# A change to a kernel

A Trainium2 kernel in raw Bass. Each change is traced through the code before it is run; then its result is given, and at the end why.

## The inputs

From the reference program:

~~~python
kernel_name = 'mk_xattn_ffn_d1_seqx_r8_068f8f'
~~~

The reference program's inputs, by name, type and shape:

~~~text
x: float32 [8, 128, 512]
ctx_4096: float32 [8, 128, 512]
L0_xattn_Wq: float32 [512, 4096]
L0_xattn_Wk: float32 [512, 512]
L0_xattn_Wv: float32 [512, 512]
L0_xattn_Wo: float32 [4096, 512]
L0_ffn_w_gate: float32 [1376, 512]
L0_ffn_w_up: float32 [1376, 512]
L0_ffn_w_down: float32 [512, 1376]
~~~

## The kernel

This version passes the check below. Parts that the changes do not touch are left out, as marked.

~~~python
from contextlib import ExitStack
import concourse.bass as bass
from concourse import mybir
F32 = mybir.dt.float32
F16 = mybir.dt.float16
I32 = mybir.dt.int32
ALU = mybir.AluOpType
ACT = mybir.ActivationFunctionType
AX = mybir.AxisListType
P = 128
B, T, H = 8, 128, 512
TOK = B * T
HC = H // P
NG, GH, D = 4, 8, 128
FF = 1376
FT = -(-FF // P)
BLK = 32
QUADS = 16
UNITS = 3 * FT
X_SCALE = 2.0 ** 6
W_SCALE = 2.0 ** 10
QKV_SCALE = 2.0 ** 6
P_SCALE = 2.0 ** 12
PROJ_OUT = QKV_SCALE / (X_SCALE * W_SCALE)
HEAD_OUT = QKV_SCALE / (P_SCALE * QKV_SCALE)
WO_OUT = 1.0 / (QKV_SCALE * W_SCALE)
SCORE = float(D) ** -0.5 / QKV_SCALE ** 2
QMAX = 65535.0
ROUND1 = 1.5 * 2.0 ** 23
SIG_STEPS = 65536.0
WMAX = 7.0
KB = 256
AHEAD = 2
Q_AHEAD = 6
STEPS = NG * QUADS
LATE = STEPS - Q_AHEAD
P_ACT = range(5, 10)
OQ_PIECES = [(0, 0, 2), (0, 2, 5), (0, 5, FT)] + [(b, *span) for b in range(1, B) for span in ((0, 5), (5, FT))]
X2_AT = {60: (0, 1), 61: (2, 3), 62: (4, 5), 63: (6,)}
EARLY = 4
SLOT_OF = (5, 9, 13, 25)
WO_AT = (1, 2, 3, 4, 5, 6, 13, 14)
WQ_AT = (7, 8, 8, 9, 10, 10, 11, 11)
def units_at(t, stage):
    n = t - stage
    return (EARLY + n // 2,) if n >= 0 and n % 2 == 0 and EARLY + n // 2 < UNITS else ()
def units_in(slot, stage):
    return tuple(v for v, s in enumerate(SLOT_OF) if s + stage == slot)
def wo_at(t):
    g, k = t // QUADS, t % QUADS
    return tuple((g + 1) * GH + j for j in range(GH) if WO_AT[j] == k and g < NG - 1)
def wq_at(t):
    g, k = t // QUADS, t % QUADS
    return tuple((g + 1) * GH + j for j in range(GH) if WQ_AT[j] == k and g < NG - 1)
def build(nc, x, ctx_t, wq, wk, wv, wo, w_units, w_ready, out):
    stack = ExitStack()
    with stack:
        arena = stack.enter_context(nc.sbuf_tensor("arena", [P, 204 * KB], F32))
        def f32(kb, n):
            return arena[:, kb * KB:kb * KB + n]
        def f16(kb, n):
            return arena[:, kb * KB:kb * KB + n // 2].bitcast(F16)
        def small(name, shape, dt=F32):
            return stack.enter_context(nc.sbuf_tensor(name, shape, dt))
        def sem(name):
            return stack.enter_context(nc.semaphore(name))
        src_t = f16(0, 6 * 8192).rearrange("p (s r c t) -> p s r c t", s=6, r=2, c=HC)
        kv = f16(0, 5 * 8192).rearrange("p (s r t) -> p s r t", s=5, r=4)
        kv5 = f16(0, 5 * 8192).rearrange("p (s r u t) -> p s r u t", s=5, r=4, u=2)
        wq_s = f16(96, 8192).rearrange("p (r c n) -> p r c n", r=2, c=HC)
        wo_s = f16(112, 16384).rearrange("p (b r h n) -> p b r h n", b=2, r=2, h=GH)
# ... lines 72 to 82 left out
        ctx_raw = f32(144, 4096).rearrange("p (c t) -> p c t", c=HC)
        xln = f32(144, 4096).rearrange("p (b h) -> p b h", b=B)
        wkv_raw = f32(96, 4096).rearrange("p (m c n) -> p m c n", m=2, c=HC)
        wkv_s = f16(128, 8192).rearrange("p (m r c n) -> p m r c n", m=2, r=2, c=HC)
# ... lines 87 to 104 left out
        bn = small("bn", [P, B, 6])
        mv = small("mv", [P, B, 2])
        veps = small("veps", [P, B])
        rstd = small("rstd", [P, B])
        amax = small("amax", [P, 2, 16])
        wscale = small("wscale", [P, 2, 16])
# ... lines 111 to 119 left out
        QX, QG, QU, QP, QO = range(5)
        psum = stack.enter_context(nc.psum_tensor("bank", [P, 8, 512], F32))
        banks = [psum[:, i, :] for i in range(8)]
        SC, OB, YB, QB, WB = 0, 4, 5, 6, 7
# ... lines 124 to 131 left out
        ident_set, mhalf_set, stats_set, warm_set = sem("ident_set"), sem("mhalf_set"), sem("stats_set"), sem("warm_set")
        src_hi, src_lo = sem("src_hi"), sem("src_lo")
        wk_hi, wk_lo, wv_hi, wv_lo = sem("wk_hi"), sem("wk_lo"), sem("wv_hi"), sem("wv_lo")
        kv_mm, kv_hi, kv_free = sem("kv_mm"), sem("kv_hi"), sem("kv_free")
        xt_mm, xt_hi, xt_free = sem("xt_mm"), sem("xt_hi"), sem("xt_free")
        ln_stat, ln_mv = sem("ln_stat"), sem("ln_mv")
        ln_var, ln_rstd, ln_out = sem("ln_var"), sem("ln_rstd"), sem("ln_out")
        wq_hi, wq_lo, wo_hi, wo_lo = sem("wq_hi"), sem("wq_lo"), sem("wo_hi"), sem("wo_lo")
        nraw_out = sem("nraw_out")
# ... lines 141 to 143 left out
        wo_mm, y_add = sem("wo_mm"), sem("y_add")
        q_mm, q_hi, q_lo = sem("q_mm"), sem("q_hi"), sem("q_lo")
        amax_out, wscale_fl, wscale_out, w_norm, w_clip, w_round, w_dq, w_hi, w_lo = (
            sem(n) for n in ("amax_out", "wscale_fl", "wscale_out", "w_norm", "w_clip", "w_round", "w_dq", "w_hi", "w_lo"))
        ln2_stat, ln2_mv, ln2_var, ln2_rstd, ln2_out = (sem(n) for n in ("ln2_stat", "ln2_mv", "ln2_var", "ln2_rstd", "ln2_out"))
# ... lines 149 to 172 left out
        def _(sp):
# ... lines 174 to 179 left out
            def load_wq(n):
                if n >= 2:
                    sp.wait_ge(wq_lo, n - 1)
                sp.dma_start(wq_raw[:, n % 2], wq_d[:, :, n * D:(n + 1) * D]).then_inc(wq_loaded[n % 2], 16)
            def load_wo(n):
                if n >= 2:
                    sp.wait_ge(wo_lo, n - 1)
                sp.dma_start(wo_raw[:, n % 2], wo[n * D:(n + 1) * D, :]).then_inc(wo_loaded[n % 2], 16)
            def load_unit(v):
                if v >= 1:
                    sp.wait_ge(w_norm, v)
                sp.dma_start(f_raw, units_d[:, v, :]).then_inc(f_loaded, 16)
            def store_unit(v):
                sp.wait_ge(w_lo, v + 1)
                sp.dma_start(ready_d[:, v, :], f_out[:, v % 2].rearrange("p r n -> p (r n)")).then_inc(w_stored[v % 2], 16)
            def turn_p(t):
                sp.wait_ge(p_lo, t + 1)
                sp.dma_start_transpose(pt_s[:, t % 2].rearrange("p r c (h t) -> p (r c h) t", h=4),
                                       p_16[:, t % 2].rearrange("p r n -> p (r n)")).then_inc(pt_loaded[t % 2], 16)
            def load_turned(dst, u, loaded):
                sp.dma_start_transpose(dst.rearrange("p r (c n) -> p (r c) n", n=P), w_ready[u]).then_inc(loaded, 16)
# ... lines 201 to 214 left out
            for t in range(STEPS):
# ... lines 216 to 232 left out
                if t == STEPS - QUADS + 1:
                    sp.wait_ge(pv_mm, STEPS - QUADS)
                    for j, s in enumerate(w_stored):
                        sp.wait_ge(s, 16 * ((2 * FT + 1 - j) // 2))
# ... lines 237 to 240 left out
            for j, s in enumerate(w_stored):
                sp.wait_ge(s, 16 * ((UNITS + 1 - j) // 2))
            sp.wait_ge(wo_mm, STEPS)
            for u in range(FT):
                load_turned(wd_s[:, u], 2 * FT + u, wd_loaded)
# ... lines 246 to 250 left out
        def _(pe):
            def three(bank, a, b, chunks, start=True, stop=True):
                last = None
                for c in range(chunks):
                    for n, (i, j) in enumerate(((0, 0), (0, 1), (1, 0))):
                        last = nc.tensor.matmul(bank, a(i, c), b(j, c), start=start and c == 0 and n == 0,
                                                stop=stop and c == chunks - 1 and n == 2)
                return last
            def k_tile(slot, n, half, g):
                pe.wait_ge(kv_free, n)
                three(banks[g][:, :], lambda r, c: wkv_s[:, 0, r, c, g * D:(g + 1) * D],
                      lambda r, c: src_t[:, slot, r, c, half * 512:(half + 1) * 512], HC).then_inc(kv_mm, 1)
            def v_tile(slot, n, tile, j):
                pe.wait_ge(kv_free, n)
                three(banks[j][:, :], lambda r, c: src_t[:, slot, r, c, tile * P:(tile + 1) * P],
                      lambda r, c: wkv_s[:, 1, r, c, :], HC).then_inc(kv_mm, 1)
            def transpose_x(b):
                pe.wait_ge(ln_out, b + 1)
                pe.wait_ge(xt_free, b + 1)
                for c in range(HC):
                    mm = nc.tensor.transpose(banks[4 + b % 4][:, c * P:(c + 1) * P], xln[:, b, c * P:(c + 1) * P], ident[:, :])
                mm.then_inc(xt_mm, 1)
            def keep_warm(n):
                for _ in range(n):
                    nc.tensor.matmul(banks[OB][:, :], warm[:, 0:P], warm[:, :], start=True, stop=True)
            pe.wait_ge(warm_set, 1)
            keep_warm(8)
            pe.wait_ge(kv_free, NG)
            for c in range(HC):
                pe.wait_ge(wk_lo, c + 1)
                pe.wait_ge(src_lo, c + 1)
                for g in range(NG):
                    for n, (i, j) in enumerate(((0, 0), (0, 1), (1, 0))):
                        mm = nc.tensor.matmul(banks[g][:, :], wkv_s[:, 0, i, c, g * D:(g + 1) * D], src_t[:, 0, j, c, 0:512],
                                              start=c == 0 and n == 0, stop=c == HC - 1 and n == 2)
                    if c == HC - 1:
                        mm.then_inc(kv_mm, 1)
# ... lines 288 to 298 left out
            for i in range(2):
                pe.wait_ge(xt_free, i * 4 + 8)
                for g in range(NG):
                    k_tile(5, i * 4 + 16 + g + 1, i, g)
            def q_head(f, i):
                h, pair = 2 * (f % 4) + i, f % QUADS // 4
                return three(banks[QB + f % 2][:, i * 256:i * 256 + 256],
                             lambda r, c: wq_s[:, r, c, h * D:(h + 1) * D],
                             lambda r, c: src_t[:, 5, r, c, pair * 256:(pair + 1) * 256], HC)
            def q_first(f):
                if f % QUADS < 4:
                    pe.wait_ge(wq_lo, f // QUADS * GH + 2 * (f % QUADS) + 2)
                if f >= 2:
                    pe.wait_ge(q_lo, f - 1)
                q_head(f, 0)
            def q_second(f):
                q_head(f, 1).then_inc(q_mm, 1)
            def scores(t):
                g, k = t // QUADS, t % QUADS
                b, hq, buf = k // 2, k % 2, t // 4 % 2
                if t % 4 < 2:
                    pe.wait_ge(q_lo, t + 2 + t % 4)
                for j in range(2):
                    if t >= 2:
                        pe.wait_ge(exp_out, 4 * t - 6 + 2 * j)
                    for hh in (2 * j, 2 * j + 1):
                        h = hq * 4 + hh
                        o = banks[SC + 2 * (t % 2) + j][:, (hh % 2) * 256:(hh % 2) * 256 + 256].rearrange("p (u t) -> p u t", u=2)
                        for n, (i, r) in enumerate(((0, 0), (0, 1), (1, 0))):
                            mm = nc.tensor.matmul(o, q_s[:, buf, i, h, (b % 2) * P:(b % 2) * P + P],
                                                  kv5[:, g + 1, r, :, b * P:(b + 1) * P], start=n == 0, stop=n == 2)
                mm.then_inc(sc_mm, 1)
            def head_out(t):
                g, b = t // QUADS, t % QUADS // 2
                pe.wait_ge(pt_loaded[t % 2], 16 * (t // 2 + 1))
                for c in range(2):
                    for n, (i, r) in enumerate(((0, 0), (0, 1), (1, 0))):
                        mm = nc.tensor.matmul(banks[OB][:, :], kv[:, g + 1, 2 + i, (c * B + b) * P:(c * B + b + 1) * P],
                                              pt_s[:, t % 2, r, c, :], start=c == 0 and n == 0, stop=c == 1 and n == 2)
                mm.then_inc(pv_mm, 1)
            def project(t):
                par, hq = t // QUADS % 2, t % 2
                if t % QUADS == 0:
                    pe.wait_ge(wo_lo, t // QUADS * GH + GH)
                if hq == 0 and t >= 2:
                    pe.wait_ge(y_add, t // 2)
                pe.wait_ge(o_hi, t + 1)
                for hh in range(4):
                    for r in range(2):
                        nc.tensor.matmul(banks[YB][:, :], o_s[:, 0, hh * P:(hh + 1) * P], wo_s[:, par, r, hq * 4 + hh, :],
                                         start=hq == 0 and hh == 0 and r == 0, stop=False)
                pe.wait_ge(o_lo, t + 1)
                for hh in range(4):
                    mm = nc.tensor.matmul(banks[YB][:, :], o_s[:, 1, hh * P:(hh + 1) * P], wo_s[:, par, 0, hq * 4 + hh, :],
                                          start=False, stop=hq == 1 and hh == 3)
                mm.then_inc(wo_mm, 1)
            def transpose_x2(b):
                pe.wait_ge(ln2_out, b + 1)
                if b >= 2:
                    pe.wait_ge(x2_copied, b - 1)
                for c in range(HC):
                    mm = nc.tensor.transpose(banks[QB + b % 2][:, c * P:(c + 1) * P], xln2[:, b, c * P:(c + 1) * P], ident[:, :])
                mm.then_inc(x2_mm, 1)
            pe.wait_ge(xt_free, 12)
            pe.wait_ge(kv_free, 28)
            for f in range(4):
                q_first(f)
                q_second(f)
                if f == 1:
                    scores(0)
                if f == 3:
                    scores(1)
            for i in range(B):
                if i >= 2:
                    pe.wait_ge(kv_free, 27 + i)
                three(banks[OB + i % 2][:, :], lambda r, c: src_t[:, 5, r, c, i * P:(i + 1) * P],
                      lambda r, c: wkv_s[:, 1, r, c, :], HC).then_inc(kv_mm, 1)
            for f in range(4, Q_AHEAD):
                q_first(f)
                q_second(f)
            pe.wait_ge(kv_free, 36)
            for t in range(STEPS):
                f = t + Q_AHEAD
                if t + AHEAD < STEPS:
                    scores(t + AHEAD)
                for b in X2_AT.get(t, ()):
                    transpose_x2(b)
                if t >= 1:
                    project(t - 1)
                if f < STEPS:
                    q_first(f)
                head_out(t)
                if f < STEPS:
                    q_second(f)
            project(STEPS - 1)
            keep_warm(12)
            transpose_x2(B - 1)
            pe.wait_ge(worst_out, 1)
            nc.tensor.transpose(banks[SC][0:2, 0:P], worst[:, 0, :], ident[:, :]).then_inc(x_turned, 1)
            pe.wait_ge(ones_set, 1)
            pe.wait_ge(x_diag, 1)
            nc.tensor.matmul(banks[SC + 1][:, 0:2], ones[0:2, :], x_worst[0:2, 1:3], start=True, stop=True).then_inc(x_spread, 1)
            keep_warm(12)
            def ffn_part(m, th, t, c):
                for n, (i, j) in enumerate(((0, 0), (0, 1), (1, 0))):
                    mm = nc.tensor.matmul(banks[t % 4][:, :], wgu[:, m * FT + t, i, c * P:(c + 1) * P],
                                          xq[:, j, c, th * 512:(th + 1) * 512],
                                          start=c == 0 and n == 0, stop=c == HC - 1 and n == 2)
                return mm
            def ffn_tiles(m, th, first, mm_sem, free_sem):
                for t in range(first, FT):
                    pe.wait_ge(free_sem, th * FT + t + 1)
                    for c in range(HC):
                        mm = ffn_part(m, th, t, c)
                    mm.then_inc(mm_sem, 1)
            pe.wait_ge(wg_loaded, 16 * FT)
            for c in range(HC):
                pe.wait_ge(xq_lo, c + 1)
                for t in range(3):
                    mm = ffn_part(0, 0, t, c)
                    if c == HC - 1:
                        mm.then_inc(g_mm, 1)
            for c in range(HC):
                mm = ffn_part(0, 0, 3, c)
            mm.then_inc(g_mm, 1)
# ... lines 424 to 442 left out
            for b in range(B):
                if b >= 4:
                    pe.wait_ge(y_ready, b - 3)
                for t in range(FT):
                    for i, (batch, first, end) in enumerate(OQ_PIECES):
                        if batch == b and first == t:
                            pe.wait_ge(oq_lo, i + 1)
                    for m, (h, r) in enumerate(((0, 0), (0, 1), (1, 0))):
                        mm = nc.tensor.matmul(banks[b % 4][:, :], oq[:, h, t, b * P:(b + 1) * P], wd_s[:, t, r, :],
                                              start=t == 0 and m == 0, stop=t == FT - 1 and m == 2)
                mm.then_inc(d_mm, 1)
        @block.scalar
        def _(act):
            def hi(dst, src, scale):
                return nc.scalar.activation(dst, src, ACT.Copy, scale=scale)
            def wq_upper(n):
                act.wait_ge(wq_loaded[n % 2], 16 * (n // 2 + 1))
                hi(wq_s[:, 0, :, n % GH * D:(n % GH + 1) * D], wq_raw[:, n % 2], W_SCALE).then_inc(wq_hi, 1)
            def wo_upper(n):
                act.wait_ge(wo_loaded[n % 2], 16 * (n // 2 + 1))
                hi(wo_s[:, n // GH % 2, 0, n % GH, :], wo_raw[:, n % 2], W_SCALE).then_inc(wo_hi, 1)
            def unit_hi(v):
                act.wait_ge(w_dq, v + 1)
                if v >= 2:
                    act.wait_ge(w_stored[v % 2], 16 * (v // 2))
                hi(f_out[:, v % 2, 0], f_w[:, v % 2], W_SCALE).then_inc(w_hi, 1)
            def k_hi(n, src, half, g, bank):
                act.wait_ge(kv_mm, n)
                at = half * 512 + src * TOK
                hi(kv[:, 1 + g, 0, at:at + 512], banks[bank][:, :], PROJ_OUT).then_inc(kv_hi, 1)
            def v_hi(n, col, bank):
                act.wait_ge(kv_mm, n)
                hi(kv[:, 1:5, 2, col:col + P], banks[bank][:, :].rearrange("p (g d) -> p g d", g=NG), PROJ_OUT).then_inc(kv_hi, 1)
            def xt_upper(b):
                act.wait_ge(xt_mm, b + 1)
                hi(src_t[:, 5, 0, :, b * P:(b + 1) * P], banks[4 + b % 4][:, :].rearrange("p (c t) -> p c t", c=HC),
                   X_SCALE).then_inc(xt_hi, 1)
            def q_upper(f):
                act.wait_ge(q_mm, f + 1)
                head = 2 * (f % 4)
                hi(q_s[:, f // 4 % 2, 0, head:head + 2, :], banks[QB + f % 2][:, :].rearrange("p (h t) -> p h t", h=2),
                   PROJ_OUT).then_inc(q_hi, 1)
            def exps(t):
                if t >= 2:
                    act.wait_ge(p_lo, t - 1)
                act.wait_ge(max_out, t + 1)
                for hh in range(4):
                    bank = banks[SC + 2 * (t % 2) + hh // 2]
                    nc.scalar.activation(p_s[:, t % 2, :, hh, :],
                                         bank[:, (hh % 2) * 256:(hh % 2) * 256 + 256].rearrange("p (c t) -> p c t", c=2), ACT.Exp,
                                         bias=nmax[:, hh:hh + 1], scale=SCORE,
                                         accum_out=psums[:, t % 2, hh:hh + 1]).then_inc(exp_out, 1)
            def p_upper(t):
                act.wait_ge(norm_out, t + 1)
                hi(p_16[:, t % 2, 0, :], p_s[:, t % 2].rearrange("p c h t -> p (c h t)"), 1.0).then_inc(p_hi, 1)
            def copy_x2(b):
                act.wait_ge(x2_mm, b + 1)
                nc.scalar.activation(x2t[:, :, b * P:(b + 1) * P], banks[QB + b % 2][:, :].rearrange("p (c t) -> p c t", c=HC),
                                     ACT.Copy, scale=1.0).then_inc(x2_copied, 1)
            for c in range(HC):
                act.wait_ge(wk_loaded[c], 16)
                hi(wkv_s[:, 0, 0, c], wkv_raw[:, 0, c], W_SCALE).then_inc(wk_hi, 1)
                act.wait_ge(ctx_loaded[c], 16)
                hi(src_t[:, 0, 0, c, 0:512], ctx_raw[:, c, 0:512], X_SCALE).then_inc(src_hi, 1)
            act.wait_ge(ctx_loaded[HC], 16)
            hi(src_t[:, 0, 0, :, 512:TOK], ctx_raw[:, :, 512:TOK], X_SCALE).then_inc(src_hi, 1)
            act.wait_ge(wv_loaded, 16)
            hi(wkv_s[:, 1, 0], wkv_raw[:, 1], W_SCALE).then_inc(wv_hi, 1)
            for slot in range(32):
                if slot == 24:
                    q_upper(0)
                    q_upper(1)
                    exps(0)
                    q_upper(2)
                    q_upper(3)
                    exps(1)
                if slot < 8:
                    k_hi(slot + 1, 0, slot // 4, slot % 4, slot)
                elif slot < 16:
                    v_hi(slot + 1, (slot - 8) * P, slot % 4)
                    if slot >= 12:
                        xt_upper(2 * (slot - 12))
                        xt_upper(2 * (slot - 12) + 1)
                elif slot < 24:
                    if slot == 16:
                        act.wait_ge(wv_lo, 1)
                    k_hi(slot + 1, 1, (slot - 16) // 4, slot % 4, slot % 4)
                    wq_upper(slot - 16)
                else:
                    v_hi(slot + 1, TOK + (slot - 24) * P, OB + slot % 2)
                    wo_upper(slot - 24)
                for v in units_in(slot, 2):
                    unit_hi(v)
                if slot == 25:
                    p_upper(0)
            for f in range(4, Q_AHEAD):
                q_upper(f)
            for t in range(STEPS):
                f = t + Q_AHEAD
                if t + 1 < STEPS:
                    p_upper(t + 1)
                for v in units_at(t, 2):
                    unit_hi(v)
                for n in wo_at(t):
                    wo_upper(n)
                if t + AHEAD < STEPS:
                    exps(t + AHEAD)
                for b in X2_AT.get(t, ()):
                    copy_x2(b)
                act.wait_ge(pv_mm, t + 1)
                if t >= 1:
                    act.wait_ge(wo_mm, t)
                hi(o_s[:, 0, :], banks[OB][:, :], HEAD_OUT).then_inc(o_hi, 1)
                if f < STEPS:
                    q_upper(f)
            copy_x2(B - 1)
            def rounded(dst, src, q):
                return nc.scalar.activation(dst, src, ACT.Copy, scale=qc[:, q, 6:7])
            def xq_half(i):
                act.wait_ge(xq_clip, i + 1)
                hi(xq[:, 0, i % HC, (i // HC) * 512:(i // HC) * 512 + 512], x2t[:, i % HC, (i // HC) * 512:(i // HC) * 512 + 512],
                   0.5).then_inc(xq_hi, 1)
            act.wait_ge(x2_copied, 8)
            act.wait_ge(q_inv, 1)
            for i in range(2 * HC):
                c, th = i % HC, i // HC
                rounded(x2t_i[:, c, th * 512:(th + 1) * 512], x2t[:, c, th * 512:(th + 1) * 512], QX).then_inc(xq_round, 1)
                if i >= 1:
                    xq_half(i - 1)
            xq_half(2 * HC - 1)
            act.wait_ge(q_inv, 2)
            rounded(top_i[:, 0:1], worst_all[:, 0, 0:1], QG).then_inc(top_round, 1)
            for t in range(FT + 1):
                if t < FT:
                    rounded(gate_i[:, t, :], gate[:, t, :], QG).then_inc(g_round, 1)
                if t == 0:
                    act.wait_ge(top_clip, 1)
                    nc.scalar.activation(top[:, 1:2], top[:, 0:1], ACT.Sigmoid, scale=qc[:, QG, 3:4]).then_inc(top_step, 1)
                    act.wait_ge(top_step, 1)
                    nc.scalar.activation(top_i[:, 2:3], top[:, 1:2], ACT.Copy, scale=SIG_STEPS).then_inc(top_step, 1)
                    act.wait_ge(top_step, 2)
                    nc.scalar.activation(top[:, 3:4], top_i[:, 2:3], ACT.Relu, bias=QMAX, scale=-1.0).then_inc(top_step, 1)
                if t >= 1:
                    s, z = (t - 1) % 4, t - 1
                    act.wait_ge(g_clip, z + 1)
                    if z >= 4:
# ... lines 589 to 609 left out
            def oq_half(i):
                b, first, end = OQ_PIECES[i]
                act.wait_ge(oq_clip, i + 1)
                hi(oq[:, 0, first:end, b * P:(b + 1) * P], up[:, first:end, b * P:(b + 1) * P], 0.5).then_inc(oq_hi, 1)
# ... lines 614 to 620 left out
        def _(dve):
            def lo(dst, src, part, scale):
                return nc.vector.scalar_tensor_tensor(out=dst, in0=src, scalar=scale, in1=part, op0=ALU.mult, op1=ALU.subtract)
            chained = [0]
            def chain(instruction):
                chained[0] += 1
                instruction.then_inc(dve_chain, 1)
                dve.wait_ge(dve_chain, chained[0])
            dve.sem_inc(kv_free, 4)
            dve.sem_inc(xt_free, 4)
            dve.sem_inc(g_free, 3)
            nc.vector.memset(mhalf[:, :], -0.5).then_inc(mhalf_set, 1)
            nc.vector.memset(stats[:, :, :, :], 0.0).then_inc(stats_set, 1)
            dve.wait_ge(stats_set, 1)
            def k_lo(n, src, half, g, bank):
                dve.wait_ge(kv_hi, n)
                at = half * 512 + src * TOK
                lo(kv[:, 1 + g, 1, at:at + 512], banks[bank][:, :], kv[:, 1 + g, 0, at:at + 512], PROJ_OUT).then_inc(kv_free, 1)
            def v_lo(n, col, bank):
                dve.wait_ge(kv_hi, n)
                lo(kv[:, 1:5, 3, col:col + P], banks[bank][:, :].rearrange("p (g d) -> p g d", g=NG),
                   kv[:, 1:5, 2, col:col + P], PROJ_OUT).then_inc(kv_free, 1)
            def xt_lower(b):
                dve.wait_ge(xt_hi, b + 1)
                cols = slice(b * P, (b + 1) * P)
                lo(src_t[:, 5, 1, :, cols], banks[4 + b % 4][:, :].rearrange("p (c t) -> p c t", c=HC), src_t[:, 5, 0, :, cols],
                   X_SCALE).then_inc(xt_free, 1)
            def wq_lower(n):
                dve.wait_ge(wq_hi, n + 1)
                at = slice(n % GH * D, (n % GH + 1) * D)
                lo(wq_s[:, 1, :, at], wq_raw[:, n % 2], wq_s[:, 0, :, at], W_SCALE).then_inc(wq_lo, 1)
            def wo_lower(n):
                dve.wait_ge(wo_hi, n + 1)
                par, j = n // GH % 2, n % GH
                lo(wo_s[:, par, 1, j, :], wo_raw[:, n % 2], wo_s[:, par, 0, j, :], W_SCALE).then_inc(wo_lo, 1)
            def q_lower(f):
                dve.wait_ge(q_hi, f + 1)
                buf, head = f // 4 % 2, 2 * (f % 4)
                lo(q_s[:, buf, 1, head:head + 2, :], banks[QB + f % 2][:, :].rearrange("p (h t) -> p h t", h=2),
                   q_s[:, buf, 0, head:head + 2, :], PROJ_OUT).then_inc(q_lo, 1)
            def maxima(t):
                dve.wait_ge(sc_mm, t + 1)
                s = SC + 2 * (t % 2)
                nc.vector.tensor_reduce(nraw[:, :], psum[:, s:s + 2, :].rearrange("p b (h t) -> p (b h) t", h=2),
                                        AX.X, ALU.max, negate=True).then_inc(nraw_out, 1)
                dve.wait_ge(nraw_out, t + 1)
                nc.vector.tensor_scalar(nmax[:, :], nraw[:, :], SCORE, None, ALU.mult).then_inc(max_out, 1)
            def p_lower(t):
                dve.wait_ge(p_hi, t + 1)
                lo(p_16[:, t % 2, 1, :], p_s[:, t % 2].rearrange("p c h t -> p (c h t)"), p_16[:, t % 2, 0, :], 1.0).then_inc(p_lo, 1)
            def reciprocals(t):
                dve.wait_ge(exp_out, 4 * t + 4)
                nc.vector.reciprocal(rsum[:, t % 2, :], psums[:, t % 2, :]).then_inc(rsum_out, 1)
            def unit_scales(v):
                s = v % 2
                dve.wait_ge(f_loaded, (v + 1) * 16)
                if v >= 2:
                    dve.wait_ge(w_dq, v - 1)
                nc.vector.tensor_reduce(amax[:, s, :], f_raw.rearrange("p (n k) -> p n k", k=BLK), AX.X, ALU.max,
                                        apply_absolute_value=True).then_inc(amax_out, 1)
                dve.wait_ge(amax_out, v + 1)
                nc.vector.tensor_scalar(wscale[:, s, :], amax[:, s, :], 1.0 / WMAX, 1e-12, ALU.mult, ALU.max).then_inc(wscale_fl, 1)
                dve.wait_ge(wscale_fl, v + 1)
                nc.vector.reciprocal(winv[:, s, :], wscale[:, s, :]).then_inc(wscale_out, 1)
            def unit_round(v):
                w = f_w[:, v % 2, :]
                dve.wait_ge(w_norm, v + 1)
                nc.vector.tensor_scalar(w, w, ROUND1, ROUND1 - WMAX - 1, ALU.add, ALU.max).then_inc(w_clip, 1)
                dve.wait_ge(w_clip, v + 1)
                nc.vector.tensor_scalar(w, w, ROUND1 + WMAX, ROUND1, ALU.min, ALU.subtract).then_inc(w_round, 1)
            def unit_lo(v):
                dve.wait_ge(w_hi, v + 1)
                lo(f_out[:, v % 2, 1], f_w[:, v % 2], f_out[:, v % 2, 0], W_SCALE).then_inc(w_lo, 1)
            def y_extremes(b):
                nc.vector.tensor_reduce(y_ext[:, b, 0:1], y[:, b, :], AX.X, ALU.max)
                nc.vector.tensor_reduce(y_ext[:, b, 1:2], y[:, b, :], AX.X, ALU.min).then_inc(y_ext_out, 1)
            def ln2_stats(b):
                dve.wait_ge(y_add, (NG - 1) * B + b + 1)
                nc.vector.bn_stats(bn[:, b, :], y[:, b, :]).then_inc(ln2_stat, 1)
                dve.wait_ge(ln2_stat, b + 1)
                nc.vector.bn_aggr(mv[:, b, :], bn[:, b, :]).then_inc(ln2_mv, 1)
                dve.wait_ge(ln2_mv, b + 1)
                nc.vector.tensor_scalar(veps[:, b:b + 1], mv[:, b, 1:2], 1e-5, None, ALU.add).then_inc(ln2_var, 1)
                if b == B - 1:
                    y_extremes(b)
            def ln2_apply(b):
                dve.wait_ge(ln2_rstd, b + 1)
                nc.vector.tensor_scalar(xln2[:, b, :], y[:, b, :], mv[:, b, 0:1], rstd[:, b:b + 1], ALU.subtract, ALU.mult).then_inc(ln2_out, 1)
                if b < B - 1:
                    y_extremes(b)
                dve.wait_ge(y_ext_out, b + 1)
                nc.vector.tensor_scalar(stats[:, QX, :, b], y_ext[:, b, :], mv[:, b, 0:1], rstd[:, b:b + 1],
                                        ALU.subtract, ALU.mult).then_inc(x2_stat, 1)
            def add_y(t):
                b = t % QUADS // 2
                dve.wait_ge(wo_mm, t + 1)
                nc.vector.scalar_tensor_tensor(out=y[:, b, :], in0=banks[YB][:, :], scalar=WO_OUT, in1=y[:, b, :],
                                               op0=ALU.mult, op1=ALU.add).then_inc(y_add, 1)
            for c in range(HC):
                dve.wait_ge(wk_hi, c + 1)
                lo(wkv_s[:, 0, 1, c], wkv_raw[:, 0, c], wkv_s[:, 0, 0, c], W_SCALE).then_inc(wk_lo, 1)
                dve.wait_ge(src_hi, c + 1)
                lo(src_t[:, 0, 1, c, 0:512], ctx_raw[:, c, 0:512], src_t[:, 0, 0, c, 0:512], X_SCALE).then_inc(src_lo, 1)
            dve.wait_ge(src_hi, HC + 1)
            lo(src_t[:, 0, 1, :, 512:TOK], ctx_raw[:, :, 512:TOK], src_t[:, 0, 0, :, 512:TOK], X_SCALE).then_inc(src_lo, 1)
            dve.wait_ge(wv_hi, 1)
            lo(wkv_s[:, 1, 1], wkv_raw[:, 1], wkv_s[:, 1, 0], W_SCALE).then_inc(wv_lo, 1)
            for slot in range(32):
                if slot == 8:
                    for b in range(B):
                        dve.wait_ge(ln_stat, b + 1)
                        nc.vector.bn_aggr(mv[:, b, :], bn[:, b, :]).then_inc(ln_mv, 1)
                    dve.wait_ge(ln_mv, B)
                    nc.vector.tensor_scalar(veps[:, :], mv[:, :, 1], 1e-5, None, ALU.add).then_inc(ln_var, 1)
                    dve.wait_ge(ln_rstd, 1)
                    for b in range(B):
                        nc.vector.tensor_scalar(xln[:, b, :], y[:, b, :], mv[:, b, 0:1], rstd[:, b:b + 1],
                                                ALU.subtract, ALU.mult).then_inc(ln_out, 1)
                if slot == 24:
                    q_lower(0)
                    q_lower(1)
                    maxima(0)
                    q_lower(2)
                    reciprocals(0)
                    q_lower(3)
                    maxima(1)
                if slot < 8:
                    k_lo(slot + 1, 0, slot // 4, slot % 4, slot)
                    if slot == 0:
                        dve.wait_ge(x_loaded, 16)
                    nc.vector.bn_stats(bn[:, slot, :], y[:, slot, :]).then_inc(ln_stat, 1)
                elif slot < 16:
                    v_lo(slot + 1, (slot - 8) * P, slot % 4)
                    if slot >= 12:
                        xt_lower(2 * (slot - 12))
                        xt_lower(2 * (slot - 12) + 1)
                elif slot < 24:
                    k_lo(slot + 1, 1, (slot - 16) // 4, slot % 4, slot % 4)
                    wq_lower(slot - 16)
                else:
                    v_lo(slot + 1, TOK + (slot - 24) * P, OB + slot % 2)
                    wo_lower(slot - 24)
                if slot == 25:
                    reciprocals(1)
                if slot == 26:
                    p_lower(0)
                for v in units_in(slot, 0):
                    unit_scales(v)
                for v in units_in(slot, 1):
                    unit_round(v)
                for v in units_in(slot, 3):
                    unit_lo(v)
            for f in range(4, Q_AHEAD):
                q_lower(f)
            for t in range(STEPS):
                f = t + Q_AHEAD
                final = t >= STEPS - QUADS
                if t + AHEAD < STEPS:
                    maxima(t + AHEAD)
                if t + 1 < STEPS:
                    p_lower(t + 1)
                for v in units_at(t, 0):
                    unit_scales(v)
                for v in units_at(t, 1):
                    unit_round(v)
                for v in units_at(t, 3):
                    unit_lo(v)
                for n in wo_at(t):
                    wo_lower(n)
                if t >= 2 and t % 2 == 0:
                    add_y(t - 1)
                if t + AHEAD < STEPS:
                    reciprocals(t + AHEAD)
                for n in wq_at(t):
                    wq_lower(n)
                if final and t % QUADS >= 2 and t % 2 == 0:
                    ln2_stats(t % QUADS // 2 - 1)
                dve.wait_ge(o_hi, t + 1)
                lo(o_s[:, 1, :], banks[OB][:, :], o_s[:, 0, :], HEAD_OUT).then_inc(o_lo, 1)
                if f < STEPS:
                    q_lower(f)
                if final and t % QUADS >= 2 and t % 2 == 0:
                    ln2_apply(t % QUADS // 2 - 1)
            nc.vector.memset(ones, 1.0).then_inc(ones_set, 1)
            add_y(STEPS - 1)
            ln2_stats(B - 1)
            ln2_apply(B - 1)
            def quantisers(number, tensors):
# ... lines 809 to 818 left out
                if number == 1:
                    dve.wait_ge(x_turned, 1)
                    nc.vector.tensor_reduce(x_worst[0:2, 0:1], banks[SC][0:2, 0:P], AX.X, ALU.max).then_inc(x_top, 1)
                    dve.wait_ge(x_top, 1)
                    nc.vector.tensor_scalar(x_worst[0:2, 1:3], ident[0:2, 0:2], x_worst[0:2, 0:1], None, ALU.mult).then_inc(x_diag, 1)
                    dve.wait_ge(x_spread, 1)
                    chain(nc.vector.tensor_copy(worst_all[:, 0, :], banks[SC + 1][:, 0:2]))
# ... lines 826 to 828 left out
                for c, w, worth, sign in sets:
                    op = nc.vector.tensor_scalar(c[:, 2:3], w[:, 0:1], w[:, 1:2], 1.0 / QMAX, ALU.add, ALU.mult)
                chain(op)
                for c, w, worth, sign in sets:
                    op = nc.vector.tensor_scalar(c[:, 3:4], c[:, 2:3], worth, 1e-12, ALU.mult, ALU.max)
                chain(op)
                for c, w, worth, sign in sets:
                    op = nc.vector.reciprocal(c[:, 4:5], c[:, 3:4])
                chain(op)
                for c, w, worth, sign in sets:
                    op = nc.vector.tensor_scalar(c[:, 6:7], c[:, 4:5], worth, sign, ALU.mult, ALU.mult)
                op.then_inc(q_inv, 1)
                for c, w, worth, sign in sets:
                    op = nc.vector.tensor_scalar(c[:, 4:5], c[:, 4:5], worth, -1.0, ALU.mult, ALU.mult)
                chain(op)
                for c, w, worth, sign in sets:
                    op = nc.vector.tensor_scalar(c[:, 5:6], w[:, 1:2], c[:, 4:5], ROUND1, ALU.mult, ALU.add)
                chain(op)
                for c, w, worth, sign in sets:
                    op = nc.vector.tensor_scalar(c[:, 7:8], c[:, 5:6], ROUND1, -QMAX, ALU.subtract, ALU.max)
                chain(op)
                for (q, _, _), (c, w, worth, sign) in zip(tensors, sets):
                    nc.vector.tensor_scalar(c[:, 5:6], c[:, 7:8], -1.0, None, ALU.mult)
                    if q == QG:
                        nc.vector.tensor_scalar(c[:, 10:11], c[:, 3:4], 1.0 / SIG_STEPS, None, ALU.mult)
                    elif q == QP:
                        nc.vector.tensor_tensor(c[:, 10:11], c[:, 3:4], qc[:, QU, 3:4], ALU.mult)
                    else:
                        nc.vector.tensor_scalar(c[:, 9:10], c[:, 3:4], 2.0 / W_SCALE, None, ALU.mult)
                    op = nc.vector.tensor_scalar(c[:, 8:9], c[:, 7:8], QMAX, None, ALU.add)
                op.then_inc(q_set, 1)
                dve.wait_ge(q_set, number)
            def clip(dst, src, q):
                return nc.vector.tensor_scalar(dst, src, qc[:, q, 7:8], qc[:, q, 8:9], ALU.max, ALU.min)
# ... lines 863 to 874 left out
            def evacuate(dst, q, n, mm_sem, free_sem):
                th, t = n // FT, n % FT
                dve.wait_ge(mm_sem, n + 1)
                nc.vector.tensor_scalar(dst[:, t, th * 512:(th + 1) * 512], banks[t % 4][:, :], 1.0, None,
                                        ALU.mult, ALU.max, accum_out=stats[:, q, 0, n:n + 1])
                nc.vector.tensor_reduce(stats[:, q, 1, n:n + 1], banks[t % 4][:, :], AX.X, ALU.min, negate=True).then_inc(free_sem, 1)
# ... lines 881 to 887 left out
            def gate_clip(t):
                dve.wait_ge(g_round, t + 1)
                clip(gate[:, t, :], gate_i[:, t, :], QG).then_inc(g_clip, 1)
            def gate_product(t):
                dve.wait_ge(sig_clip, t + 1) if t < FT - 1 else dve.wait_ge(sig_end, 1)
                nc.vector.tensor_tensor_reduce(gate[:, t, :], sig[:, t % 4, :], gate[:, t, :], 1.0, 0.0,
                                               ALU.mult, ALU.max, stats[:, QP, 1, t:t + 1]).then_inc(gs_out, 1)
            gate_clip(0)
            for t in range(FT):
# ... lines 897 to 903 left out
                if t == 2:
                    dve.wait_ge(top_step, 3)
                    nc.vector.tensor_scalar(top[:, 3:4], top[:, 3:4], -1.0, QMAX, ALU.mult, ALU.add).then_inc(top_out, 1)
                    dve.wait_ge(top_out, 1)
                    nc.vector.tensor_tensor(stats[:, QP, 0, 0:1], top[:, 3:4], top[:, 0:1], ALU.mult).then_inc(top_out, 1)
                if t == FT - 1:
                    gate_product(t)
# ... lines 911 to 915 left out
            def clips(t):
                dve.wait_ge(u_round, t + 1)
                clip(up[:, t, :], up_i[:, t, :], QU).then_inc(u_clip, 1)
                if t not in P_ACT:
                    dve.wait_ge(p_round, t + 1)
                    clip(gate[:, t, :], gate_i[:, t, :], QP).then_inc(p_clip, 1)
# ... lines 922 to 936 left out
            for i in range(len(OQ_PIECES) + 5):
# ... lines 938 to 947 left out
                if i >= 7 and i % 2 == 1:
                    d = (i - 7) // 2
                    dve.wait_ge(d_mm, d + 1)
                    nc.vector.scalar_tensor_tensor(out=y[:, d, :], in0=banks[d % 4][:, :], scalar=qc[:, QO, 9:10], in1=y[:, d, :],
                                                   op0=ALU.mult, op1=ALU.add).then_inc(y_ready, 1)
        @block.gpsimd
        def _(pool):
# ... lines 955 to 959 left out
            def normalise(t):
                pool.wait_ge(rsum_out, t + 1)
                for hh in range(4):
                    done = nc.gpsimd.tensor_scalar(p_s[:, t % 2, :, hh, :], p_s[:, t % 2, :, hh, :], rsum[:, t % 2, hh:hh + 1], P_SCALE,
                                                   ALU.mult, ALU.mult)
                done.then_inc(norm_out, 1)
            def wq_upper(n):
                j = n % GH
                pool.wait_ge(q_mm, (n // GH - 1) * QUADS + 13 + j // 2)
                pool.wait_ge(wq_loaded[j % 2], 16 * (n // 2 + 1))
                nc.gpsimd.tensor_scalar(wq_s[:, 0, :, j * D:(j + 1) * D], wq_raw[:, j % 2], W_SCALE, 1.0,
                                        ALU.mult, ALU.mult).then_inc(wq_hi, 1)
            def blocks(ap):
                return ap.rearrange("p (n k) -> p n k", k=BLK)
            def spread(scales):
                return scales.unsqueeze(2).to_broadcast([P, H // BLK, BLK])
            def unit_normalise(v):
                s = v % 2
                pool.wait_ge(wscale_out, v + 1)
                if v >= 2:
                    pool.wait_ge(w_lo, v - 1)
                nc.gpsimd.tensor_tensor(blocks(f_w[:, s, :]), blocks(f_raw), spread(winv[:, s, :]), ALU.mult).then_inc(w_norm, 1)
            def unit_dequantise(v):
                w = blocks(f_w[:, v % 2, :])
                pool.wait_ge(w_round, v + 1)
                nc.gpsimd.tensor_tensor(w, w, spread(wscale[:, v % 2, :]), ALU.mult).then_inc(w_dq, 1)
            def ln2_root(b):
                pool.wait_ge(ln2_var, b + 1)
                nc.gpsimd.tensor_tensor(rstd[:, b:b + 1], veps[:, b:b + 1], mhalf[:, b:b + 1], ALU.pow).then_inc(ln2_rstd, 1)
            for slot in range(32):
                if slot == 8:
                    pool.wait_ge(mhalf_set, 1)
                    pool.wait_ge(ln_var, 1)
                    nc.gpsimd.tensor_tensor(rstd[:, :], veps[:, :], mhalf[:, :], ALU.pow).then_inc(ln_rstd, 1)
                if slot == 24:
                    normalise(0)
# ... lines 996 to 1013 left out
            def all_reduce(n, m=1):
                pool.wait_ge(worst_out, n)
                nc.gpsimd.partition_all_reduce(worst_all[:, 0:m, :].rearrange("p m n -> p (m n)"),
                                               worst[:, 0:m, :].rearrange("p m n -> p (m n)"), P,
                                               bass.bass_isa.ReduceOp.max).then_inc(worst_red, 1)
            all_reduce(2)
            for t in range(FT - 1):
                pool.wait_ge(sig_left, t + 1)
                nc.gpsimd.tensor_scalar(sig[:, t % 4, :], sig[:, t % 4, :], 1.0, -QMAX, ALU.mult, ALU.add).then_inc(sig_clip, 1)
            all_reduce(3, 2)
            pool.wait_ge(q_set, 3)
            for n, t in enumerate(P_ACT):
                pool.wait_ge(p_left, n + 1)
                nc.gpsimd.tensor_scalar(gate[:, t, :], gate[:, t, :], -1.0, qc[:, QP, 8:9], ALU.mult, ALU.add).then_inc(p_back, 1)
            all_reduce(4)
def kernel(**inputs):
# ... lines 1030 to 1034 left out
    def padded(w, axis):
        width = [(0, 0), (0, 0)]
        width[axis] = (0, FT * P - FF)
        return _np.pad(w, width)
# ... lines 1039 to 1051 left out
    for name, a in laid_out.items():
        arrays[f"in_{name}"] = _np.ascontiguousarray(a)
        args.append(nc.dram_tensor(f"in_{name}", a.shape, _mybir.dt.from_np(a.dtype), kind="ExternalInput").ap())
    args.append(nc.dram_tensor("w_ready", (UNITS, P, 2 * H), F16, kind="Internal").ap())
    args.append(nc.dram_tensor("out_0", (B, T, H), F32, kind="ExternalOutput").ap())
# ... lines 1057 to 1060 left out
~~~

## The check

Each version is built for the chip and then run in the instruction-level simulator with its race detector on. The run must end, and the outputs must be finite and agree with the reference within bounds. A version can fail by a data race, a semaphore race, a deadlock, NaN or inf, wrong values, a read of memory that it has not written, or a refusal by the build. The simulator fills memory that was never written with NaN and refuses most reads of bytes that still belong to an earlier tile. The race detector takes semaphore waits and drains, with what follows from them, as order. Queue order serves between TensorE's matmuls and transposes, except in the row-tile case below; on another engine it does not order a compute instruction's write after an earlier compute instruction's read, whatever the distance. It also counts as data races, when nothing orders them, two engines on one PSUM bank and 32-partition quadrant, reads included; two matmuls from different row tiles of one tiling mode into one bank and quadrant; and two Pool instructions in which different Q7 cores both read or both write the same 16 partitions, the cores being counted from each operand's start partition. A wait on an engine's compute instruction covers its earlier compute instructions. Most reads of SBUF or PSUM bytes last written under another tensor's name are refused, padding included.

## Change 1, to the kernel above

~~~diff
--- before.py
+++ after.py
@@ -36,9 +36,9 @@
 LATE = STEPS - Q_AHEAD
 P_ACT = range(5, 10)
 OQ_PIECES = [(0, 0, 2), (0, 2, 5), (0, 5, FT)] + [(b, *span) for b in range(1, B) for span in ((0, 5), (5, FT))]
-X2_AT = {60: (0, 1), 61: (2, 3), 62: (4, 5), 63: (6,)}
+X2_AT = {58: (0, 1), 59: (2, 3), 60: (4,), 61: (5,), 63: (6,)}
 EARLY = 4
-SLOT_OF = (5, 9, 13, 25)
+SLOT_OF = (5, 9, 13, 18)
 WO_AT = (1, 2, 3, 4, 5, 6, 13, 14)
 WQ_AT = (7, 8, 8, 9, 10, 10, 11, 11)
 def units_at(t, stage):
@@ -354,42 +354,50 @@
                 mm.then_inc(wo_mm, 1)
             def transpose_x2(b):
                 pe.wait_ge(ln2_out, b + 1)
+                if b < 2:
+                    pe.wait_ge(q_lo, STEPS - 1 + b)
                 if b >= 2:
                     pe.wait_ge(x2_copied, b - 1)
                 for c in range(HC):
                     mm = nc.tensor.transpose(banks[QB + b % 2][:, c * P:(c + 1) * P], xln2[:, b, c * P:(c + 1) * P], ident[:, :])
                 mm.then_inc(x2_mm, 1)
-            pe.wait_ge(xt_free, 12)
-            pe.wait_ge(kv_free, 28)
-            for f in range(4):
-                q_first(f)
-                q_second(f)
-                if f == 1:
-                    scores(0)
-                if f == 3:
-                    scores(1)
-            for i in range(B):
+            def v_of_x(i):
                 if i >= 2:
                     pe.wait_ge(kv_free, 27 + i)
                 three(banks[OB + i % 2][:, :], lambda r, c: src_t[:, 5, r, c, i * P:(i + 1) * P],
                       lambda r, c: wkv_s[:, 1, r, c, :], HC).then_inc(kv_mm, 1)
+            pe.wait_ge(xt_free, 12)
+            for t in range(AHEAD):
+                for f in (2 * t, 2 * t + 1):
+                    q_first(f)
+                    q_second(f)
+                v_of_x(t)
+                if t == 0:
+                    pe.wait_ge(kv_free, 28)
+                scores(t)
+            for i in range(AHEAD, B):
+                v_of_x(i)
             for f in range(4, Q_AHEAD):
                 q_first(f)
                 q_second(f)
-            pe.wait_ge(kv_free, 36)
             for t in range(STEPS):
                 f = t + Q_AHEAD
                 if t + AHEAD < STEPS:
                     scores(t + AHEAD)
-                for b in X2_AT.get(t, ()):
-                    transpose_x2(b)
                 if t >= 1:
                     project(t - 1)
                 if f < STEPS:
                     q_first(f)
+                if t < QUADS and t % 2 == 0:
+                    pe.wait_ge(kv_free, 29 + t // 2)
+                if t < STEPS - 1:
+                    for b in X2_AT.get(t, ()):
+                        transpose_x2(b)
                 head_out(t)
                 if f < STEPS:
                     q_second(f)
+            for b in X2_AT[STEPS - 1]:
+                transpose_x2(b)
             project(STEPS - 1)
             keep_warm(12)
             transpose_x2(B - 1)
@@ -509,13 +517,9 @@
             act.wait_ge(wv_loaded, 16)
             hi(wkv_s[:, 1, 0], wkv_raw[:, 1], W_SCALE).then_inc(wv_hi, 1)
             for slot in range(32):
-                if slot == 24:
-                    q_upper(0)
-                    q_upper(1)
-                    exps(0)
-                    q_upper(2)
-                    q_upper(3)
-                    exps(1)
+                if 24 <= slot < 24 + AHEAD:
+                    q_upper(2 * (slot - 24))
+                    q_upper(2 * (slot - 24) + 1)
                 if slot < 8:
                     k_hi(slot + 1, 0, slot // 4, slot % 4, slot)
                 elif slot < 16:
@@ -530,6 +534,8 @@
                     wq_upper(slot - 16)
                 else:
                     v_hi(slot + 1, TOK + (slot - 24) * P, OB + slot % 2)
+                    if slot < 24 + AHEAD:
+                        exps(slot - 24)
                     wo_upper(slot - 24)
                 for v in units_in(slot, 2):
                     unit_hi(v)
@@ -547,14 +553,17 @@
                     wo_upper(n)
                 if t + AHEAD < STEPS:
                     exps(t + AHEAD)
-                for b in X2_AT.get(t, ()):
-                    copy_x2(b)
+                if t < STEPS - 1:
+                    for b in X2_AT.get(t, ()):
+                        copy_x2(b)
                 act.wait_ge(pv_mm, t + 1)
                 if t >= 1:
                     act.wait_ge(wo_mm, t)
                 hi(o_s[:, 0, :], banks[OB][:, :], HEAD_OUT).then_inc(o_hi, 1)
                 if f < STEPS:
                     q_upper(f)
+            for b in X2_AT[STEPS - 1]:
+                copy_x2(b)
             copy_x2(B - 1)
             def rounded(dst, src, q):
                 return nc.scalar.activation(dst, src, ACT.Copy, scale=qc[:, q, 6:7])
@@ -732,18 +741,11 @@
                         nc.vector.bn_aggr(mv[:, b, :], bn[:, b, :]).then_inc(ln_mv, 1)
                     dve.wait_ge(ln_mv, B)
                     nc.vector.tensor_scalar(veps[:, :], mv[:, :, 1], 1e-5, None, ALU.add).then_inc(ln_var, 1)
-                    dve.wait_ge(ln_rstd, 1)
-                    for b in range(B):
-                        nc.vector.tensor_scalar(xln[:, b, :], y[:, b, :], mv[:, b, 0:1], rstd[:, b:b + 1],
-                                                ALU.subtract, ALU.mult).then_inc(ln_out, 1)
-                if slot == 24:
-                    q_lower(0)
-                    q_lower(1)
-                    maxima(0)
-                    q_lower(2)
-                    reciprocals(0)
-                    q_lower(3)
-                    maxima(1)
+                if 24 <= slot < 24 + AHEAD:
+                    q_lower(2 * (slot - 24))
+                    if slot == 25:
+                        reciprocals(0)
+                    q_lower(2 * (slot - 24) + 1)
                 if slot < 8:
                     k_lo(slot + 1, 0, slot // 4, slot % 4, slot)
                     if slot == 0:
@@ -751,6 +753,12 @@
                     nc.vector.bn_stats(bn[:, slot, :], y[:, slot, :]).then_inc(ln_stat, 1)
                 elif slot < 16:
                     v_lo(slot + 1, (slot - 8) * P, slot % 4)
+                    if slot == 8:
+                        dve.wait_ge(ln_rstd, 1)
+                    if slot < 12:
+                        for b in (2 * (slot - 8), 2 * (slot - 8) + 1):
+                            nc.vector.tensor_scalar(xln[:, b, :], y[:, b, :], mv[:, b, 0:1], rstd[:, b:b + 1],
+                                                    ALU.subtract, ALU.mult).then_inc(ln_out, 1)
                     if slot >= 12:
                         xt_lower(2 * (slot - 12))
                         xt_lower(2 * (slot - 12) + 1)
@@ -759,9 +767,11 @@
                     wq_lower(slot - 16)
                 else:
                     v_lo(slot + 1, TOK + (slot - 24) * P, OB + slot % 2)
+                    if slot < 24 + AHEAD:
+                        maxima(slot - 24)
+                    if slot == 26:
+                        reciprocals(1)
                     wo_lower(slot - 24)
-                if slot == 25:
-                    reciprocals(1)
                 if slot == 26:
                     p_lower(0)
                 for v in units_in(slot, 0):
~~~

### Trace

1. The diff, in order.
- Constants: `X2_AT` spreads its transposes over t=58..61 and 63. `SLOT_OF[3]` goes from 25 to 18, moving unit 3.
- PE `transpose_x2`: new waits `q_lo >= STEPS - 1 + b` for b<2, on banks 6 and 7 (`SC, OB, YB, QB, WB = 0, 4, 5, 6, 7`).
- PE prologue: order q0 q1 v0 scores0 q2 q3 v1 scores1 v2..v7; `kv_free` 28 moves to before scores(0).
- PE main loop: `kv_free` 36 becomes 29+t//2 on even t<16; x2 transposes go after `project`; t=63's go after the loop.
- ACT: `q_upper`, `exps` split over slots 24 and 25; x2 copies follow PE.
- DVE: `xln` spread over slots 8..11, after `v_lo`; `q_lower`, `maxima`, `reciprocals` spread over slots 24..26.

2. Prologue on PE. `xt_free >= 12` is 4 initial plus 8 `xt_lower`, so banks 4..7 are evacuated. q0 goes to bank 6, q1 to bank 7, v0 to bank 4. None needs `kv_free`: the K tiles use banks 0..3. Before scores(0), `pe.wait_ge(kv_free, 28)` equals 4+24, which covers every K tile; that frees banks 0..3 and completes K hi and lo. scores(0) waits `q_lo` 2 (heads 0..3). q2 waits `q_lo` 1, q3 waits 2, v1 uses bank 5, scores(1) waits `q_lo` 4 and uses banks 2, 3. v2 waits `kv_free` 29, which is v0's `v_lo`; v7 waits 34, v5's.

3. Does this cycle with ACT and DVE?
- ACT slot 24: q_upper 0,1; v_hi(25); exps(0); wo_upper(0).
- DVE slot 24: q_lower 0,1; v_lo(25); maxima(0); wo_lower(0).
- PE reaches scores(0) after `q_lo` 2, so `sc_mm` 1 arrives, then `max_out` 1, then exps(0), then `wo_hi`, then wo_lower(0).
- Slot 25: q2 and q3 are issued after scores(0). DVE does q_lower(2), reciprocals(0) on `exp_out` 4, q_lower(3), v_lo(26), maxima(1). scores(1) needs `q_lo` 4, which DVE has passed before maxima(1) waits for it. exps(1) follows.
- p_upper(0) at the end of ACT slot 25 needs Pool's normalise(0), which needs reciprocals(0), already issued. Slot 26: reciprocals(1) needs `exp_out` 8, from ACT slot 25. p_lower(0) follows.
No cycle appears in these lines.

4. `nmax` is one buffer. Could maxima(1) overwrite it while exps(0) reads it? `reciprocals(0)` in slot 25 waits `exp_out` 4 before maxima(1). maxima(2), at t=0, comes after reciprocals(1) in slot 26, which waits `exp_out` 8. Both are ordered, and moving reciprocals(1) one slot later keeps it in front of maxima(2).

5. Weakened V wait. head_out(t) reads V column tiles b=t//2 of context and x. The x tile b is v_lo number 25+b, so `kv_free` = 4+25+b = 29+b: t=0 gives 29, t=8 gives 33, t=14 gives 36. The data read is covered.

6. But head_out(0) also writes bank OB=4, which v_of_x(6) last filled; its evacuation is `kv_free` 35, and the new wait asks only 29. Is bank 4 a data race with ACT `v_hi` or DVE `v_lo` of tile 6? In iteration 0 PE first runs `q_first(6)`, with `pe.wait_ge(q_lo, f - 1)`, i.e. 5. The fifth `q_lo` is q_lower(4), in DVE's loop after all 32 slots, so after v_lo(32). A wait on a DVE instruction covers its earlier ones, and each v_lo waited for its `kv_hi`. Both readers of bank 4 are therefore finished. The same wait clears bank 5 for project(0), issued at t=1. The race is closed by `q_lo` 5.

7. scores(2) at t=0 precedes that wait: banks 0 and 1 need `exp_out` 2 then 4, which it waits for; its q data comes from q0,q1, ordered by `q_lo` 4 earlier. Safe.

8. Region reuse: `wo_s` half 1 spans 128..144 KB, the bytes of `wkv_s`. ACT writes it first at t=1 (n=8), after v_hi(32) waited `kv_mm` 32, so the last V matmul is done.

9. `xln` shares its bytes with `ctx_raw`. At slot 8 `dve.wait_ge(ln_rstd, 1)` still precedes the first write. Pool's increment follows `ln_var`, which follows DVE's reads of `ctx_raw`; ACT's reads were covered by `src_hi`. Slots 9..11 write new b ranges with `mv` and `rstd` settled. `ln_out` still counts to 8. v_lo(9..12) now interleaves, so a PE order that put transpose_x before the first V tiles would block; PE's order there is in left-out lines. The printed ACT order puts xt_upper(0) only after v_hi(13), at slot 12, and the printed DVE order puts xt_lower(0) only after all eight `xln`.

10. Unit 3: scales at 18, round 19, hi 20, lo 21. unit_scales waits `f_loaded` 64 and `w_dq` 2; unit_hi waits `w_dq` 4 and `w_stored[1]` 16; unit_normalise waits `w_lo` 2. These hold buffer reuse for parity 1. Units stay in the order 0,1,2,3. The SP loading and storing order and the Pool unit loop are left out; a hard-coded load behind `load_wo` would hang, but the helper `units_in` makes the table the common source.

11. X2 at the end. ln2_apply(b) is issued at DVE t=50+2b: b=4 at 58, b=5 at 60, b=6 at 62. PE uses b=4 at 60, b=5 at 61, b=6 after the loop. For b=5 DVE needs `o_hi` 61, from head_out(60), already issued. The Pool root for b=5 cannot sit behind normalise(63), which needs a later reciprocals.

12. Banks 6/7 at t=58: the last q's are f=62 (bank 6, `q_lo` 63) and f=63 (bank 7, `q_lo` 64); the new waits `STEPS - 1 + b` ask exactly that. q_lower(63) is in DVE t=57, reachable after head_out(57). Then b=2 waits `x2_copied` 1, b=3 waits 2, b=4 waits 3, b=5 waits 4, b=6 waits 5, b=7 waits 6: each names the previous user of that bank.

13. ACT at 58 copies before its `pv_mm` wait 59; PE transposes before head_out(58), so they meet. project(57) ahead of them needs only `o_lo` 58. At 63 both engines move b=6 outside: ACT has posted `o_hi` 64 first, and PE then runs project(63). No cycle.

14. `x2t` is now written from t=58, two iterations sooner, and its address is left out. The operands that q work used (src slot 5, `wq_s`) are last read at t=57, before the transposes each copy waits for.

15. No fault found. The riskiest new access is head_out(0)'s write to bank 4 under the weaker `kv_free` 29; `pe.wait_ge(q_lo, f - 1)` in q_first(6) closes it. What remains is left-out placement: SP's unit order, `x2t`'s bytes. A pass is forecast.

Verdict before the run: it passes the check (chance of passing: 82 in 100).

### Result

The version passed the check.

## Why change 1 passed

A near version failed with a data race:

~~~text
PsumBankConflict: PSUM bank conflict (core 0): PE WRITE(bank) and the earlier Activation READ(bank) both use PSUM bank 7, partitions 0-31, and nothing orders them: the earlier instruction is Activation instruction #543 and engine PE is only synchronized with Activation instructions through #542.
Prior Instruction I-6918 : ACT Activation wait:S[q_mm]>=64 out=[dt.float16@arena_set+79360:[[104448, 128], [1, 512]]] in=[dt.float32@bank_set+3584:[[4096, 128], [1, 512]], 0, 0.0009765625, 0] func=ActivationFunctionType.Copy  update:S[q_hi]++1
[cut]
~~~

From that version to this one:

~~~diff
--- before.py
+++ after.py
@@ -355,4 +355,6 @@
             def transpose_x2(b):
                 pe.wait_ge(ln2_out, b + 1)
+                if b < 2:
+                    pe.wait_ge(q_lo, STEPS - 1 + b)
                 if b >= 2:
                     pe.wait_ge(x2_copied, b - 1)
~~~

The weak spot is moving `X2_AT` to `58: (0, 1)`. `transpose_x2(1)` writes bank 7, whose last Q result is f=63. That result is read by `q_upper(63)` and `q_lower(63)`, both issued at t=57.

Without the added lines, PE's latest relevant wait is in `project(57)`: `o_hi` 58 and `o_lo` 58. ACT posts `o_hi` 58 immediately before `q_upper(63)`, and DVE posts `o_lo` 58 immediately before `q_lower(63)`. Both readers are left uncovered. The other wait, `ln2_out` 2, comes from DVE's t=52.

The near version's message shows this. The reader waits `S[q_mm]>=64`, which is `q_upper(63)`, instruction #543. PE is synchronized only through #542, likely the `o_hi` write.

The added `pe.wait_ge(q_lo, STEPS - 1 + b)` asks 64 for b=1. `q_lower(63)` posts that after waiting `q_hi` 64, so both readers are finished. For b=0 it asks 63, which `o_lo` 58 already implies, since `q_lower(62)` was issued at t=56.

In the first kernel these transposes stood at t=60, after `project(58)` at t=59 had waited `o_lo` 59, which follows `q_lower(63)`.

The deciding rule is the check's: two engines on one bank and quadrant need order, reads included. The PSUM page also calls such an overlap a hardware error.

The trace in hindsight. The forecast was right. Step 12 decided it: last Q's f=62 and f=63 on banks 6 and 7, `q_lo` 63 and 64 asked, and `q_lower(63)` at DVE t=57 all recount. It did not add that the b=0 wait is already implied by `o_lo` 58.

Step 2's "the K tiles use banks 0..3" holds only for the K tiles of x: `k_hi(slot + 1, 0, slot // 4, slot % 4, slot)` reads the context's from banks 0..7. Nothing follows, since the `xt_lower` behind `xt_free` 12 come after those `k_lo` on DVE.

Step 13 is false in "needs only `o_lo` 58": `project(57)` also waits `o_hi` 58. No cycle follows, since `o_lo` 58 itself follows `o_hi` 58.

Step 15 ranked bank 4 as the riskiest access, while the near run failed on bank 7; its closing by `q_lo` 5 is sound.

Steps 9, 10, 11 and 14 touch left-out PE, SP and Pool lines or the address of `x2t`; the pass settles those doubts for the simulator only.

To carry over. When a PSUM write is moved to an earlier iteration, find the bank's last readers on each engine and check that a wait before the new place covers a compute instruction's increment at or after those reads; a wait on an increment posted just before them does not.
